# A change to a kernel

A Trainium2 kernel in Tile. Each change is traced through the code before it is run; then its result is given, and at the end why.

## The inputs

From the reference program:

~~~python
kernel_name = 'mk_recurrent_d4_jaxref_r8_ff26d2'
~~~

The reference program's inputs, by name, type and shape:

~~~text
L0_attn_x: float32 [2, 1024, 128]
L0_attn_Wq: float32 [128, 1024]
L0_attn_bq: float32 [1024]
L0_attn_Wk: float32 [128, 256]
L0_attn_bk: float32 [256]
L0_attn_Wv: float32 [128, 256]
L0_attn_bv: float32 [256]
L0_attn_Wo: float32 [1024, 128]
L0_attn_bo: float32 [128]
L0_ffn_Wr: float32 [128, 8]
L0_ffn_W1: float32 [8, 128, 512]
L0_ffn_b1: float32 [8, 512]
L0_ffn_W2: float32 [8, 512, 128]
L0_ffn_b2: float32 [8, 128]
L1_attn_W_K: float32 [16, 64, 128]
L1_attn_W_Q: float32 [16, 64, 128]
L1_attn_W_V: float32 [16, 64, 128]
L1_attn_W_O: float32 [128, 1024]
L1_ffn_Wr: float32 [128, 8]
L1_ffn_Wg: float32 [8, 128, 64]
L1_ffn_Wu: float32 [8, 128, 64]
L1_ffn_Wd: float32 [8, 64, 128]
L1_ffn_Sg: float32 [128, 128]
L1_ffn_Su: float32 [128, 128]
L1_ffn_Sd: float32 [128, 128]
L1_ffn_expert_bias: float32 [8]
L2_attn_w_qkv: float32 [128, 1536]
L2_attn_b_qkv: float32 [1536]
L2_attn_w_fc: float32 [512, 128]
L2_attn_b_fc: float32 [128]
L2_attn_gamma: float32 [128]
L2_attn_beta: float32 [128]
L2_ffn_w1_w: float32 [512, 128]
L2_ffn_w1_s: float32 [512]
L2_ffn_w2_w: float32 [512, 128]
L2_ffn_w2_s: float32 [512]
L2_ffn_h1_w: float32 [512, 512]
L2_ffn_h1_s: float32 [512]
L2_ffn_h2_w: float32 [512, 512]
L2_ffn_h2_s: float32 [512]
L2_ffn_w3_w: float32 [128, 512]
L2_ffn_w3_s: float32 [128]
L3_attn_Wq: float32 [128, 1024]
L3_attn_Wkv: float32 [128, 64]
L3_attn_null_kv: float32 [64]
L3_attn_Wout: float32 [1024, 128]
L3_ffn_Wr: float32 [128, 8]
L3_ffn_br: float32 [8]
L3_ffn_W1: float32 [8, 128, 512]
L3_ffn_b1: float32 [8, 512]
L3_ffn_W2: float32 [8, 512, 128]
L3_ffn_b2: float32 [8, 128]
~~~

## The kernel

This version passes the check below. Parts that the changes do not touch are left out, as marked.

~~~python
from contextlib import ExitStack
import concourse.bass as bass
import concourse.tile as tile
from concourse import mybir
from concourse._compat import with_exitstack
from concourse.masks import make_identity
F32 = mybir.dt.float32
F32R = mybir.dt.float32r
BF = mybir.dt.bfloat16
F16 = mybir.dt.float16
I32 = mybir.dt.int32
U32 = mybir.dt.uint32
AF = mybir.ActivationFunctionType
ALU = mybir.AluOpType
AX = mybir.AxisListType
# ... lines 16 to 18 left out
T = B * S
NT = T // 128
P = 128
BIG = 1.0e30
ORDER = ((0, 1, 2, 3), (4, 0, 5, 1, 6, 2, 7, 3))
def f(ap):
    return ap.bitcast(F32)
# ... lines 26 to 33 left out
class Arena:
# ... lines 35 to 45 left out
    def get(self, shape, dt=F32, at=None):
        n = 1
        for s in shape[1:]:
            n *= s
        words = n if dt in (F32, F32R, I32, U32) else (n + 1) // 2
        n = (words + 7) // 8 * 8
        slot = next(q for q in at or sorted(self.tiles)
                    if self.tiles[q][1] == (dt is F32R) and self.top[q] + n <= self.SLOTS[q])
        v = self.tiles[slot][0][:shape[0], self.top[slot]:self.top[slot] + words]
        self.top[slot] += n
        if dt is not F32:
            v = v.bitcast(dt)
        if len(shape) > 2:
            names = "abc"[:len(shape) - 1]
            v = v.rearrange(f"p ({' '.join(names)}) -> p {' '.join(names)}", **dict(zip(names[1:], shape[2:])))
        return v
    def pair(self, shape, at=None):
        return self.get(shape, F32R, at), self.get(shape, F32R, at)
class K:
    LAG = 1
    EARLY = 1.3
    def __init__(self, tc, ctx):
# ... lines 68 to 75 left out
        self.x, self.g = t("x", [P, NT, D]), t("g", [P, NT, D])
# ... lines 77 to 82 left out
        self.V = Ring([t(f"V{i}", [P, 8, P]) for i in range(3)])
# ... lines 84 to 92 left out
        self.ar = Arena(e("arena"))
# ... lines 94 to 105 left out
    def bank(self, n=512, p=P, kind="pj"):
        t = self.banks[kind].tile([P, 512], F32, name=kind, tag="bank")
        return t[:p, :n]
# ... lines 109 to 113 left out
    def consts(self):
        nc, const = self.nc, self.const
        self.ident = const.tile([P, P], F32, name="ident")
        make_identity(nc, self.ident)
        self.minus = const.tile([P, P], F32R, name="minus")
        nc.scalar.mul(self.minus, self.ident, -1.0)
        self.tri = const.tile([P, 512], BF, name="tri")
        nc.gpsimd.memset(self.tri, 0.0)
        nc.gpsimd.affine_select(out=self.tri[:, 384:512], in_=self.tri[:, 384:512], pattern=[[-1, P]],
                                compare_op=ALU.is_ge, fill=-BIG, base=0, channel_multiplier=1)
# ... lines 124 to 128 left out
        self.low = const.tile([P, 1], F32, name="low")
# ... lines 130 to 132 left out
        for par in range(2):
            for h in range(2):
                for o, v in ((0, -1.0), (4, 1.0)):
                    nc.gpsimd.affine_select(out=s[:, :, par, :], in_=s[:, :, par, :], pattern=[[-8, 4], [0, 64]],
                                            compare_op=ALU.not_equal, fill=v, base=-32 * par - 64 * h - o,
                                            channel_multiplier=1)
# ... lines 139 to 142 left out
        for o in range(4, 8):
            nc.gpsimd.affine_select(out=l[:, :, o], in_=l[:, :, o], pattern=[[-8, 16]],
                                    compare_op=ALU.not_equal, fill=1.0, base=-o, channel_multiplier=1)
        nc.vector.tensor_reduce(self.low, l, AX.XY, ALU.add)
# ... lines 147 to 150 left out
    def split_to(self, hi, lo, src, hi_eng="a", lo_eng="v"):
        nc = self.nc
        if hi_eng == "a":
            nc.scalar.copy(hi, src)
# ... lines 155 to 163 left out
    def spread(plan, thunks, n0, n1):
        total = sum(w for _, w in thunks) or 1
        done = 0.0
        for t, w in thunks:
            plan.setdefault(n0 + min(n1 - n0 - 1, int((done + w / 2) / total * (n1 - n0))), []).append((t, w))
            done += w
    @staticmethod
    def weave(main, *others):
        n = sum(s[1] for s in main) or 1
        st = [[0, 0.0, sum(s[1] for s in l) or 1] for l, _ in others]
# ... lines 174 to 183 left out
        for (l, _), q in zip(others, st):
# ... lines 185 to 188 left out
        st = self.sp.tile([P, 8, 6], F32, name="nst", bufs=1)
# ... lines 190 to 197 left out
    def layernorm(self, b, keep):
        nc, x, xT = self.nc, self.x, self.xT
        st = {}
        def half(c):
# ... lines 202 to 209 left out
            for i in range(4):
                nc.tensor.transpose(ps[:, i * P:(i + 1) * P], self.ln[:, i, :], self.ident)
            cols = slice(i0 * P, i0 * P + 512)
            self.split_to(xT[0][:, cols], xT[1][:, cols], ps)
        return [(lambda: half(0), 3), (lambda: half(1), 3)]
# ... lines 215 to 221 left out
    def q_pair(self, proj, low, rest):
        nc = self.nc
        QA = [self.QA.next() for _ in range(2)]
        QB = [self.QB.next() for _ in range(2)]
        def part(h):
            src = proj(h)
            A, B = QA[h], QB[h]
            nc.scalar.copy(A[0:64, 0, :], src[0:64])
            nc.scalar.copy(A[64:128, 1, :], src[64:128])
            if low:
                nc.scalar.copy(A[0:64, 1, :], src[64:128])
# ... lines 233 to 235 left out
            for p in range(2):
                r = slice(64 * p, 64 * p + 64)
                if rest == "t":
                    nc.tensor.matmul(src[r], self.minus[r, r], A[r, p, :], start=False, stop=True, skip_group_check=True)
                    nc.scalar.copy(B[0:64, p, :], src[r])
# ... lines 241 to 244 left out
    def k_one(self, KA, KB, proj):
        nc = self.nc
        def part(h):
            src = proj(h)
            cols = slice(h * 512, h * 512 + 512)
            nc.scalar.copy(KA[0:64, cols], src[0:64])
            nc.scalar.copy(KB[0:64, cols], src[0:64])
            nc.vector.tensor_tensor(KA[64:128, cols], src[0:64], f(KA[0:64, cols]), ALU.subtract)
        return [(lambda h=h: part(h), 1.8) for h in range(2)]
    def k_two(self, KA, KB, proj):
        nc = self.nc
        def part(h):
            src = proj(h)
            cols = slice(h * 512, h * 512 + 512)
            nc.scalar.copy(KA[0][0:64, cols], src[0:64])
            nc.scalar.copy(KA[1][64:128, cols], src[64:128])
# ... lines 261 to 265 left out
    def max_pass(self, QA, QB, KH, null=None):
        nc = self.nc
        M = self.sp.tile([P, 2, 8], F32, name="M")
        def one(i, par):
            k, r = KH[par]
            lhsT = QA[i // 4][r:r + 64, par, (i % 4) * P:(i % 4 + 1) * P]
            init = -BIG if null is None else null[0][:, par, i:i + 1]
            acc = M[:, par, i:i + 1]
            n = (i + 1) * P
            if n > 512:
# ... lines 276 to 278 left out
                nc.vector.tensor_reduce(m0, a, AX.X, ALU.max)
                if null is not None:
# ... lines 281 to 286 left out
            junk = self.sp.tile([P, 512], BF, name="junk", bufs=1)
            nc.vector.tensor_tensor_reduce(junk[:, :w], a, self.tri[:, 512 - w:512], 1.0, init,
                                           ALU.add, ALU.max, acc)
        st = {}
        def rows():
# ... lines 292 to 294 left out
            if null is not None:
# ... lines 296 to 300 left out
        def spread():
            t = self.bank(P, p=16)
            nc.tensor.transpose(t, f(st["r"]).rearrange("p r h i -> p (r h i)"), self.ident)
# ... lines 304 to 314 left out
        def weights():
            _, pn, sums, c = null
            t = self.bank(P, p=64)
            nc.tensor.transpose(t, st["N"], self.ident)
            NM = self.sp.tile([64, P], F32, name="NN", tag="NM")
            nc.vector.tensor_copy(NM, t)
            for par in range(2):
# ... lines 322 to 325 left out
                for half in range(2):
                    r0 = 64 * half + 32 * par + 8 * c
                    i0 = 8 * par + 4 * half
                    for r in (r0, r0 + 4):
                        nc.sync.dma_start(out=sums[r:r + 1, :].rearrange("o (i q) -> o i q", q=P), in_=NM[i0:i0 + 4])
        post = [] if null is None else [(parts, 1), (lambda: None, 1), (weights, 0.3)]
# ... lines 332 to 334 left out
    def attn_steps(self, c, pro, zT, SUM):
        nc = self.nc
        QA, QB, KA, KB, V, null = (pro[k] for k in ("QA", "QB", "KA", "KB", "V", "null"))
        shared = len(KA) == 1
        accs = [None, None]
        st = {}
        def scores(half, kc):
            o = max(0, P * kc - 512 * half)
            n = 512 - o
            kk = slice(kc * P, kc * P + P)
            p = st[half, kc] = self.pp.tile([P, 2, 512], F32, name="Pt")
            if shared and n <= 256:
                s = self.bank(2 * n, kind="sc").rearrange("p (h n) -> p h n", h=2)
                nc.tensor.matmul(s, KA[0][:, kk], QA[half][:, :, o:], start=True, stop=False)
                nc.tensor.matmul(s, KB[0][0:65, kk], QB[half][0:65, :, o:], start=False, stop=True)
                nc.scalar.activation(p[:, :, o:], s, AF.Exp, scale=0.125)
            else:
                for par in range(2):
                    s = self.bank(n, kind="sc")
                    nc.tensor.matmul(s, KA[par % len(KA)][:, kk], QA[half][:, par, o:], start=True, stop=False)
                    nc.tensor.matmul(s, KB[par % len(KB)][0:65, kk], QB[half][0:65, par, o:], start=False, stop=True)
                    nc.scalar.activation(p[:, par, o:], s, AF.Exp, scale=0.125)
            if kc >= 4 * half:
                nc.gpsimd.affine_select(out=p[:, :, o:o + P], in_=p[:, :, o:o + P], pattern=[[0, 2], [1, P]],
                                        compare_op=ALU.is_ge, fill=0.0, base=0, channel_multiplier=-1)
        def values(half, kc):
            order = ORDER[half]
            n = order.index(kc)
            if n == 0:
                st["z"] = self.acc.tile([P, 512], F32, name="z", tag="z")
                accs[half] = self.ap_.tile([P, 2, 512], F32, name="A")
            z, A, p = st["z"], accs[half], st[half, kc]
            o = max(0, P * kc - 512 * half)
            last = n == len(order) - 1
            for par in range(2):
                nc.tensor.matmul(z[64 * par:64 * par + 64, o:], V[par](kc), p[:, par, o:],
                                 start=(n == 0), stop=(last and null is None), skip_group_check=null is not None)
            if last and null is not None:
                nc.tensor.matmul(z, null[1], null[0][:, 512 * half:512 * half + 512],
                                 start=False, stop=True, skip_group_check=True)
            if last:
                nc.scalar.copy(zT[:, 512 * half:512 * half + 512], z)
            if n == 1:
                first = st[half, order[0]]
# ... lines 379 to 383 left out
        def sums():
            for half in range(2):
                for par in range(2):
                    r = 64 * half + 32 * par
                    nc.tensor.matmul(SUM[r:r + 32, :], self.E[:, 24 - 8 * c:56 - 8 * c], accs[half][:, par, :],
# ... lines 389 to 391 left out
        def step(n):
            if n < len(idx):
                scores(*idx[n])
            if n >= lag:
                values(*idx[n - lag])
# ... lines 397 to 399 left out
    def attn_finish(self, g, zT, SUM, Wo, bo, nsum):
        nc = self.nc
        st = {}
        def recip():
            R = self.pp.tile([P, 2, 512], F32, name="R", tag="Pt")
            if nsum is not None:
                nc.vector.tensor_tensor(R[:, 0, :], nsum, SUM, ALU.add)
            for q in range(4):
                cols = slice(q * P, q * P + P)
                nc.vector.reciprocal(R[:, 0, cols], (SUM if nsum is None else R[:, 0, :])[:, cols])
# ... lines 410 to 412 left out
            nc.vector.scalar_tensor_tensor(st["r"], R[:, 0, :], self.low, f(h), ALU.mult, ALU.subtract)
        def scale(half, c):
            rows = slice(64 * half, 64 * half + 64)
            cols = slice(512 * half, 512 * half + 512)
# ... lines 417 to 419 left out
        def proj(half, i):
            if i == 0:
                st["o"] = self.bank()
            for c in range(4):
                nc.tensor.matmul(st["o"][:, i * P:(i + 1) * P], zT[c][:, (4 * half + i) * P:(4 * half + i + 1) * P],
                                 Wo[:, c, :], start=(c == 0), stop=(c == 3))
            if i == 3:
                o = st["o"].rearrange("p (i d) -> p i d", d=P)
                s = self.s[:, 4 * half:4 * half + 4, :]
                if g == 1:
                    nc.vector.tensor_tensor(s, s, o, ALU.add)
                elif bo is not None:
                    nc.vector.tensor_tensor(s, o, bo.to_broadcast((P, 4, P)), ALU.add)
                else:
                    nc.scalar.copy(s, o)
        th = []
        for half in range(2):
            th += [(lambda h=half, c=c: scale(h, c), 0.4) for c in range(4)]
            th += [(lambda h=half, i=i: proj(h, i), 0.9) for i in range(4)]
        return [(recip, 2)], th
    def gate(self, b):
        nc = self.nc
        def half(h):
# ... lines 443 to 446 left out
        return [(lambda: half(0), 1), (lambda: half(1), 1)]
# ... lines 448 to 450 left out
    def prologue(self, n):
# ... lines 452 to 454 left out
        same = lambda i: i in self.jobs and self.jobs[i][0] is L
        if same(n + 1):
            prep = L.prep(*self.jobs[n + 1][1:])
            early = L.early(*self.jobs[n + 1][1:])
        if same(n + 2):
            load = [(lambda: L.load(*self.jobs[n + 2][1:]), 0)]
        return (p["k"] + p["m0"],
                p["q1"] + prep + p["m1"] + p["rows"] + (p["more"] or [(lambda: None, 1.5)]) + load + early + p["spread"])
    def job(self, n, side, after=([], [])):
# ... lines 464 to 470 left out
        self.zs.append(zT)
# ... lines 472 to 477 left out
    def logits(self, L, w, tiles, bias):
        nc, xT = self.nc, self.xT
        n = len(tiles)
        ps = self.bank(8 * n)
# ... lines 482 to 484 left out
        ps = ps.rearrange("p (n e) -> p n e", e=8)
        if bias is None:
            nc.vector.tensor_copy(L, ps)
        else:
            nc.vector.tensor_tensor(L, ps, bias.to_broadcast((P, n, 8)), ALU.add)
        return L
    def softmax8(self, p, L, m):
        nc = self.nc
        sh = tuple(L.shape)
        nc.vector.tensor_reduce(m[:, :, 0], L, AX.X, ALU.max)
        nc.vector.tensor_tensor(p, L, m.to_broadcast(sh), ALU.subtract)
        nc.scalar.activation(p, p, AF.Exp)
        nc.vector.tensor_reduce(m[:, :, 0], p, AX.X, ALU.add)
        nc.vector.reciprocal(m, m)
        nc.vector.tensor_tensor(p, p, m.to_broadcast(sh), ALU.mult)
    def top2(self, V, vals, hots, W, b):
        nc = self.nc
        sh = tuple(V.shape)
        for j in range(2):
            m, h = vals[j], hots[j]
            nc.vector.tensor_reduce(m[:, :, 0], V, AX.X, ALU.max)
            nc.vector.tensor_tensor(h, V, m.to_broadcast(sh), ALU.is_equal)
            nc.vector.tensor_tensor(h, h, self.prefer.to_broadcast(sh), ALU.mult)
            nc.vector.tensor_reduce(b[:, :, 0], h, AX.X, ALU.max)
            nc.vector.tensor_tensor(h, h, b.to_broadcast(sh), ALU.is_equal)
            if j == 0:
                nc.vector.scalar_tensor_tensor(W, h, -BIG, V, ALU.mult, ALU.add)
                V = W
        return vals, hots
class Layer0:
# ... lines 515 to 518 left out
    def begin(self):
        k, nc, ar = self.k, self.k.nc, self.k.ar
        Wq, bq, Wk, bk, Wv, bv, Wo, bo, rope = self.a
        self.cs = ar.get([P, 2, S], at="b")
        self.t, self.ts = (Ring([ar.get([P, 512], at="c") for _ in range(2)]) for _ in range(2))
# ... lines 524 to 533 left out
        nc.scalar.dma_start(out=self.bvb[:, 0, :], in_=row(bv).to_broadcast((P, 256)))
        nc.scalar.dma_start(out=self.bob[:, 0, :], in_=row(bo).to_broadcast((P, P)))
        self.bo = self.bob
    def load(self, b, c):
# ... lines 538 to 542 left out
        if kh is not None:
# ... lines 544 to 559 left out
    def prep(self, b, c):
        k = self.k
        r = self.raw.pop((b, c))
        th = []
        for n, ring in (("q", k.qw), ("k", k.kw), ("v", k.vw)):
            if n in r:
# ... lines 566 to 569 left out
                th.append((lambda n=n, w=w: k.split_to(*w, r[n], "a", "p"), 0.3))
# ... lines 571 to 578 left out
        st = {}
# ... lines 580 to 593 left out
        th, self.q = self.rotary(b, self.w["q"], self.bq[:, c:c + 1])
# ... lines 595 to 597 left out
    def prologue(self, b, c):
        k, nc = self.k, self.k.nc
        more = []
        if c % 4 == 0:
            V, wv = k.V.next(), self.w["v"]
            self.V = V
            def vproj(j):
# ... lines 605 to 609 left out
                nc.vector.tensor_tensor(V[:, 4 * j:4 * j + 4, :], ps.rearrange("p (i d) -> p i d", d=P),
                                        self.bvb[:, :, vc].to_broadcast((P, 4, P)), ALU.add)
            more = [(lambda j=j: vproj(j), 1.3) for j in range(2)]
# ... lines 613 to 616 left out
        if kh is not None:
# ... lines 618 to 621 left out
            if (b, c) == (0, 0):
                self.K = K
                q = [[k1[0], more[0], q[0], k2[0], self.q1, k1[1], more[1]], [q[1], k2[1]]]
                k2, more = [None] * 2, []
        if (b, c) != (0, 0):
            q = [[q[0]] + [t for t in k1[:1] if t], [q[1]] + [t for t in k1[1:] if t]]
        KA, KB = self.K
        m0, m1, rows, spread = k.max_pass(QA, QB, [(KA[0:64], 0)] * 2)
        V = self.V
        vs = [lambda kc: V[:, kc, 64 * (h % 2):64 * (h % 2) + 64] for p in range(2)]
        p = {"QA": QA, "QB": QB, "KA": [KA], "KB": [KB], "V": vs, "null": None, "k": q[0], "q1": q[1],
             "m0": m0, "m1": m1 + [t for t in k2 if t], "rows": rows, "spread": spread, "more": more}
        if kh is not None:
            self.K = K
        return p
class Layer1:
    bo = None
    def __init__(self, k, WK, WQ, WV, WO):
# ... lines 640 to 642 left out
        self.raw, self.w, self.V, self.wos = {}, {}, {}, {}
    def begin(self):
        k, ar = self.k, self.k.ar
        ar.renew("bc", True)
        ar.renew("e", False)
        self.KA = [ar.get([P, S], F32R) for _ in range(2)] + k.KA
        self.KB = [ar.get([P, S], F32R) for _ in range(2)] + k.KB
# ... lines 650 to 663 left out
    def prep(self, b, c):
# ... lines 665 to 668 left out
        def qk():
            ps = k.bank(256)
            nc.tensor.transpose(ps[:, 0:P], r["q"], k.ident)
            nc.tensor.transpose(ps[:, P:256], r["k"], k.ident)
            k.split_to(*wq, ps[:, 0:P])
            k.split_to(*wk, ps[:, P:256])
        th = [(qk, 0.6)]
        if "v" in r:
            wv = self.w["v"] = k.vw.next()
            def v():
                ps = k.bank(256)
                for j in range(2):
                    nc.tensor.transpose(ps[:, j * P:(j + 1) * P], r["v"][:, j, :], k.ident)
                k.split_to(*wv, ps)
            th.append((v, 0.6))
        if c % 4 == 0:
            w = self.wos[b, c // 4] = k.wo.next()
            def o():
                ps = k.bank()
                for i in range(4):
                    nc.tensor.transpose(ps[:, i * P:(i + 1) * P], self.won[:, i * P:(i + 1) * P], k.ident)
                nc.scalar.copy(w.rearrange("p c d -> p (c d)"), ps)
            th.append((o, 0.8))
# ... lines 692 to 698 left out
    def prologue(self, b, c):
        k, nc = self.k, self.k.nc
        more = []
        if c % 2 == 0:
            V2 = self.V[b, c], self.V[b, c + 1] = k.V.next(), k.V.next()
            wv = self.w["v"]
            def vproj(j):
# ... lines 706 to 710 left out
                for n in range(2):
                    nc.scalar.copy(V2[n][:, 2 * j:2 * j + 2, :], ps[:, :, n * P:(n + 1) * P])
            more = [(lambda j=j: vproj(j), 0.7) for j in range(4)]
        QA, QB, q = k.q_pair(k.proj(b, self.w["q"]), False, "v")
        s = 2 * (c % 2)
        KA, KB = self.KA[s:s + 2], self.KB[s:s + 2]
        kth = k.k_two(KA, KB, k.proj(b, self.w["k"]))
        m0, m1, rows, spread = k.max_pass(QA, QB, [(KA[0][0:64], 0), (KA[1][64:128], 64)])
        V = self.V[b, c]
        vs = [lambda kc, p=p: V[:, kc, 64 * p:64 * p + 64] for p in range(2)]
        return {"QA": QA, "QB": QB, "KA": KA, "KB": KB, "V": vs, "null": None, "k": [q[0]] + kth,
                "q1": [q[1]], "m0": m0, "m1": m1, "rows": rows, "spread": spread, "more": more}
class Layer3:
# ... lines 724 to 727 left out
    def begin(self):
        k, nc, ar = self.k, self.k.nc, self.k.ar
# ... lines 730 to 735 left out
        self.pn = Ring([ar.get([6, S], F32R, at="b") for _ in range(2)])
        self.nsums = Ring([ar.get([P, 512], at="c") for _ in range(2)])
# ... lines 738 to 743 left out
        nc.sync.dma_start(out=nb[:, 0, :], in_=null_kv.rearrange("(o d) -> o d", o=1).to_broadcast((P, 64)))
        for c in range(4):
# ... lines 746 to 748 left out
            nc.vector.tensor_tensor(t, t, nb.to_broadcast((P, 4, 64)), ALU.mult)
            nc.vector.tensor_reduce(raw[:, P + 4 * c:P + 4 * c + 4], t, AX.X, ALU.add)
# ... lines 751 to 776 left out
    def prologue(self, b, c):
        k, nc = self.k, self.k.nc
        kth = []
        if c == 0:
            self.K = KA, KB = k.KA[b], k.KB[b]
            kth = k.k_one(KA, KB, k.proj(b, tuple(t[:, 0:P] for t in self.wk)))
            V, sn = self.V, self.sn = k.V.next(), self.sn
            w = tuple(t[:, 64:144] for t in self.wk)
            def vproj(j):
# ... lines 786 to 789 left out
                nc.scalar.copy(V[:, 4 * j:4 * j + 4, 0:64], ps[:, :, 0:64])
# ... lines 791 to 795 left out
        KA, KB = self.K
        V, sn = self.V, self.sn
# ... lines 798 to 801 left out
        vs = [lambda kc: V[:, kc, 0:64] for p in range(2)]
        return {"QA": QA, "QB": QB, "KA": [KA], "KB": [KB], "V": vs, "null": (pn, self.nv), "k": [q[0]] + kth,
                "q1": [q[1]], "m0": m0, "m1": m1, "rows": rows, "spread": spread, "more": []}
class Ffn1:
    def __init__(self, k, Wr, Wg, Wu, Wd, Sg, Su, Sd, bias):
        self.k, self.a = k, (Wr, Wg, Wu, Wd, Sg, Su, Sd, bias)
    def begin(self):
        k, nc, ar = self.k, self.k.nc, self.k.ar
        Wr, Wg, Wu, Wd, Sg, Su, Sd, bias = self.a
        ar.renew("af", True)
        ar.renew("dg", False)
# ... lines 813 to 818 left out
        self.h = [ar.get([P, 512], at="de") for _ in range(5)]
        self.th = Ring([ar.get([P, 512], at="de") for _ in range(2)])
        ar.reset(m)
        raw = [ar.get([P, 5, P], at="d") for _ in range(2)]
        s, wr = ar.get([40, 4, 2, 64], at="d"), ar.get([P, 8], at="d")
        def loads():
# ... lines 825 to 829 left out
            nc.sync.dma_start(out=self.bias[:, 0, :], in_=bias.rearrange("(o d) -> o d", o=1).to_broadcast((P, 8)))
# ... lines 831 to 833 left out
            for par in range(2):
                for h in range(2):
                    nc.gpsimd.affine_select(out=s[:, :, par, :], in_=s[:, :, par, :], pattern=[[-2, 4], [0, 64]],
                                            compare_op=ALU.not_equal, fill=1.0, base=-par - 32 * h,
                                            channel_multiplier=1)
            nc.gpsimd.memset(f(self.rT), 0.0)
        def splits():
# ... lines 841 to 843 left out
            nc.scalar.copy(self.selE, s.rearrange("p c r m -> p c (r m)"))
        return [(loads, 1), (lambda: None, 3), (splits, 3)]
    def batch(self, b):
        k, nc = self.k, self.k.nc
        st = {}
        S8, S1 = [self.small[:, j] for j in range(4)], [self.tiny[:, j].rearrange("p (n o) -> p n o", o=1) for j in range(8)]
        xT, rT = k.xT, self.rT
        def route():
            L = k.logits(S8[0], self.wr, range(8 * b, 8 * b + 8), self.bias)
# ... lines 853 to 859 left out
            nc.vector.tensor_tensor(h1, h1, p1.to_broadcast((P, 8, 8)), ALU.mult)
            nc.vector.tensor_tensor(h2, h2, e.to_broadcast((P, 8, 8)), ALU.mult)
            nc.vector.tensor_tensor(h1, h1, h2, ALU.add)
            st["rw"] = h1
        def spread(c):
            t = k.bank(p=8)
            for i in range(4):
                nc.tensor.transpose(t[:, i * P:(i + 1) * P], st["rw"][:, 4 * c + i, :], k.ident)
            nc.scalar.copy(rT[0:8, :], t)
# ... lines 869 to 891 left out
        th = [(route, 2)]
# ... lines 893 to 895 left out
class Layer2:
    def __init__(self, k, attn, ffn):
        self.k, self.a, self.w = k, attn, ffn
    def first_weights(self):
        k, nc, ar = self.k, self.k.nc, self.k.ar
        w1_w, w1_s, w2_w, w2_s, h1_w, h1_s, h2_w, h2_s, w3_w, w3_s = self.w
        W = self.W = {}
# ... lines 903 to 906 left out
        self.stage = Ring([ar.get([P, 512], at="f") for _ in range(2)])
        self.ta, self.tt = (Ring([ar.get([P, 256], at="g") for _ in range(2)]) for _ in range(2))
        th = []
# ... lines 910 to 915 left out
        th.append((scales, 0))
# ... lines 917 to 919 left out
    def transposed(self, pair, src, dst):
        k, nc = self.k, self.k.nc
        st = {}
# ... lines 923 to 925 left out
        def turn():
            b = k.bank()
            for i in range(4):
                nc.tensor.transpose(b[:, i * P:(i + 1) * P], st["t"][:, i, :], k.ident)
# ... lines 930 to 932 left out
        th = []
# ... lines 934 to 937 left out
    def begin(self, pool):
# ... lines 939 to 942 left out
        W = self.W
# ... lines 944 to 947 left out
        W["b"], W["bfc"], W["fc"] = t("bqk", [1, 1024]), t("bfc", [1, P]), k.V.next()[0:64]
        W["vT"], W["bv"] = t("wvT", [P, 4, P]), t("bvT", [P, 4])
        W["ones"], W["onesr"] = t("ones1", [P, 1]), t("onesr", [1, P])
        self.gam, self.bet = t("gam", [P, 1, P]), t("bet", [P, 1, P])
        self.xn, self.o = k.V.next(), k.s
        self.G, self.srow, self.U, self.u = t("G", [P, P + 1]), t("srow", [1, P]), t("U", [P, 512]), t("u", [1, 512])
        self.am, self.A, self.AT = t("am", [P, 4, 1]), t("A", [P, 4, 64]), k.V.next()[0:64, 0:4, :].rearrange("p a b -> p (a b)")
# ... lines 955 to 957 left out
        def loads():
# ... lines 959 to 962 left out
            nc.scalar.dma_start(out=self.gam[:, 0, :], in_=row(gamma).to_broadcast((P, P)))
            nc.scalar.dma_start(out=self.bet[:, 0, :], in_=row(beta).to_broadcast((P, P)))
            nc.scalar.dma_start(out=W["bv"], in_=b_qkv[1024:1536].rearrange("(c p) -> p c", p=P))
            nc.gpsimd.memset(W["ones"], 1.0)
            nc.gpsimd.memset(W["onesr"], 1.0)
        def values():
            b = k.bank()
            for c in range(4):
                nc.tensor.transpose(b[:, c * P:(c + 1) * P], qkv[:, 1024 + c * P:1024 + (c + 1) * P], k.ident)
            nc.scalar.copy(W["vT"].rearrange("p c d -> p (c d)"), b)
        return [(loads, 0)], self.hidden("h2", h2_w, 4) + self.hidden("w3", w3_w, 1), [(values, 1)]
    def attn(self, b):
        k, nc, W = self.k, self.k.nc, self.W
        st = {}
# ... lines 977 to 982 left out
        def gram():
# ... lines 984 to 987 left out
            for i in range(8):
                mm(ps[:, P:P + 1], xn[:, i, :], W["ones"], start=(i == 0), stop=(i == 7))
            for i in range(8):
                mm(sr, W["ones"], xn[:, i, :], start=(i == 0), stop=(i == 7))
            nc.scalar.copy(self.G, ps)
            nc.scalar.copy(self.srow, sr)
        def keys():
# ... lines 995 to 999 left out
            nc.scalar.copy(self.U, ps)
            ps = k.bank(p=1)
            mm(ps, G[:, P:P + 1], W["k"], start=True, stop=True)
            nc.vector.scalar_tensor_tensor(self.u, bk, float(S), ps, ALU.mult, ALU.add)
        def scores():
# ... lines 1005 to 1013 left out
            nc.vector.tensor_reduce(m[:, :, 0], v, AX.X, ALU.max)
            nc.vector.tensor_tensor(A, v, m.to_broadcast(sh), ALU.subtract)
            nc.scalar.activation(A, A, AF.Exp, scale=0.125)
            nc.vector.tensor_reduce(m[:, :, 0], A, AX.X, ALU.add)
            nc.vector.reciprocal(m, m)
            nc.vector.tensor_tensor(A, A, m.to_broadcast(sh), ALU.mult)
        def fold():
            ps = k.bank(p=64)
            for c in range(4):
                nc.tensor.transpose(ps[:, c * P:(c + 1) * P], self.A[:, c, :], k.ident)
            AT = self.AT
            nc.scalar.copy(AT, ps)
# ... lines 1026 to 1029 left out
            nc.scalar.copy(self.U, ps)
        def fold2():
# ... lines 1032 to 1038 left out
            nc.scalar.copy(self.Wf, ps)
# ... lines 1040 to 1043 left out
            nc.scalar.copy(self.bb, ps)
# ... lines 1045 to 1057 left out
        def affine():
            nc.gpsimd.tensor_tensor(self.o, self.o, self.gam.to_broadcast((P, 8, P)), ALU.mult)
            nc.gpsimd.tensor_tensor(self.o, self.o, self.bet.to_broadcast((P, 8, P)), ALU.add)
# ... lines 1061 to 1068 left out
    def ffn(self, c):
# ... lines 1070 to 1072 left out
        st = {}
# ... lines 1074 to 1107 left out
        def turn():
            ps = k.bank(256, kind="sc")
            for i in range(2):
                nc.tensor.transpose(ps[:, i * P:(i + 1) * P], st["t"][:, i * P:(i + 1) * P], k.ident)
# ... lines 1112 to 1115 left out
class Moe:
# ... lines 1117 to 1120 left out
    def begin(self):
        k, nc, ar = self.k, self.k.nc, self.k.ar
# ... lines 1123 to 1125 left out
        self.rows, self.wt = ar.get([P, NT, 2], U32, at="g"), ar.get([P, NT, 2], at="g")
# ... lines 1127 to 1130 left out
        self.b2e = ar.get([P, P], at="dg")
        m = ar.mark()
        self.X, self.xt, self.Y = ar.get([P, nt, P], at="de"), ar.pair([P, w]), ar.get([P, nt, P], at="e")
        self.h = [ar.get([P, 2, w], at="de") for _ in range(2)]
        self.t = None if self.gelu else Ring([ar.get([P, w], at="c") for _ in range(2)])
        ends = [ar.mark()]
        ar.reset(m)
        route = self.route()
        ends.append(ar.mark())
        ar.reset(m)
        self.y = Ring([ar.get([P, P]) for _ in range(4)])
        self.cb = Ring([ar.get([P, 4, P]) for _ in range(2)])
        self.ct = ar.get([P, 512])
        ar.reset(*ends)
        pause = lambda w: (lambda: None, w)
        th = [(self.load_biases, 0), pause(3), (self.biases, 1)] + route
        th += [(lambda: self.weights(0), 0.5), (lambda: self.split(), 0.5), (lambda: self.gather(0), 1)]
        for u in range(8):
            th += [pause(2), (self.turn, 1)]
            if u < 7:
                th.append((lambda u=u: self.gather(u + 1), 1))
            th.append(pause(1))
            th += [(lambda u=u, c=c: self.up(u, c), 1 if self.gelu else 0.6) for c in (2, 3, 0, 1)]
            if self.gelu:
                th.append((self.act, 1))
            th.append(pause(2 if self.gelu else 1))
# ... lines 1157 to 1159 left out
        return th + [(lambda: None, 2)] + [(lambda i=i: self.combine(i), 1.5) for i in range(0, NT, 4)]
    def consts(self):
        nc, ar = self.k.nc, self.k.ar
        g = lambda shape, dt=F32: ar.get(shape, dt, at="g")
        C = self.C = {"iota": g([P, P], F16), "tok": g([P, NT]), "ones": g([P, P], BF), "tri": g([P, P], BF)}
        m = ar.mark()
        io, it = ar.get([P, P], I32), ar.get([P, NT], I32)
        ar.reset(m)
        nc.gpsimd.iota(io, pattern=[[1, P]], base=0, channel_multiplier=0)
        nc.vector.tensor_copy(C["iota"], io)
        nc.gpsimd.iota(it, pattern=[[P, NT]], base=0, channel_multiplier=1)
        nc.vector.tensor_copy(C["tok"], it)
        nc.vector.memset(C["ones"], 1.0)
        nc.gpsimd.affine_select(out=C["tri"], in_=C["ones"], pattern=[[1, P]], compare_op=ALU.is_ge, fill=0.0,
                                base=0, channel_multiplier=-1)
    def load_biases(self):
        self.k.nc.sync.dma_start(out=self.w1n[0:32, 0:P], in_=self.b1.rearrange("e (c p) -> (e c) p", p=P))
    def biases(self):
        k, nc = self.k, self.k.nc
        t = self.w1n[0:32, 0:P]
        ps = k.bank(32)
        nc.tensor.transpose(ps, t, k.ident[:32, :32])
# ... lines 1182 to 1184 left out
    def weights(self, e):
# ... lines 1186 to 1188 left out
        nc.sync.dma_start(out=self.b2e, in_=self.b2[e].rearrange("(o d) -> o d", o=1).to_broadcast((P, P)))
    def split(self):
        self.k.split_to(*self.w1, self.w1n)
    def gather(self, u):
        nc = self.k.nc
        for j in range(self.nt):
            ix = self.idx[:, self.nt * u + j:self.nt * u + j + 1]
            nc.gpsimd.indirect_dma_start(out=self.X[:, j, :], out_offset=None, in_=self.k.xd,
                                         in_offset=bass.IndirectOffsetOnAxis(ap=ix, axis=0))
    def turn(self):
        k, nc = self.k, self.k.nc
        for j0, m in ((0, 4), (4, 1)) if self.gelu else ((0, 3),):
            ps = k.bank(m * P)
            for j in range(m):
                nc.tensor.transpose(ps[:, j * P:(j + 1) * P], self.X[:, j0 + j, :], k.ident)
# ... lines 1204 to 1226 left out
        ps = k.bank(P)[:n]
# ... lines 1228 to 1237 left out
    def combine(self, i0):
        k, nc = self.k, self.k.nc
        acc = self.cb.next()
        for i in range(i0, i0 + 4):
            y = [self.y.next() for _ in range(2)]
# ... lines 1243 to 1249 left out
    def running_count(self, H, q, e):
        nc, C = self.k.nc, self.C
        t = self.k.bank(NT * q)
        nc.tensor.matmul(t, C["ones"], H.rearrange("p i q -> p (i q)"), start=True, stop=True)
        a = self.k.bank(NT * q)
        nc.tensor.matmul(a, C["tri"], H.rearrange("p i q -> p (i q)"), start=True, stop=True)
        t = t.rearrange("p (i q) -> p i q", q=q)
        nc.vector.memset(e[0][:, 0, :], 0.0)
        nc.vector.tensor_copy(e[0][:, 1:, :], t[:, :NT - 1, :])
        d, s = 1, 0
        while d < NT:
            nc.vector.tensor_copy(e[1 - s][:, :d, :], e[s][:, :d, :])
            nc.vector.tensor_tensor(e[1 - s][:, d:, :], e[s][:, d:, :], e[s][:, :NT - d, :], ALU.add)
# ... lines 1263 to 1265 left out
    def invert(self, slot):
        k, nc, C, ar = self.k, self.k.nc, self.C, self.k.ar
        n = 8 * self.nt
        si, lo = ar.get([P, NT, 2], I32), ar.get([P, NT, 2], I32)
        lf, hf = ar.get([P, NT, 2]), ar.get([P, NT, 2])
        Ls, Rs = Ring([ar.get([P, P], F16) for _ in range(4)]), Ring([ar.get([P, n], F16) for _ in range(4)])
        st = {}
        def digits():
            nc.vector.tensor_copy(si, slot)
            nc.vector.tensor_scalar(lo, si, 127, None, ALU.bitwise_and)
            nc.vector.tensor_scalar(si, si, 7, None, ALU.arith_shift_right)
            nc.vector.tensor_copy(lf, lo)
            nc.vector.tensor_copy(hf, si)
        def hot(i):
            st[i] = []
            for j in range(2):
                L, R = Ls.next(), Rs.next()
                nc.vector.tensor_scalar(L, C["iota"], lf[:, i, j:j + 1], None, ALU.is_equal)
                nc.vector.tensor_scalar(R, C["iota"][:, :n], hf[:, i, j:j + 1], C["tok"][:, i:i + 1],
                                        ALU.is_equal, ALU.mult)
                st[i].append((L, R))
        def step(i):
            if i < NT:
                hot(i)
            if i == 1:
                st["p"] = k.bank(n)
            if i:
                for j, (L, R) in enumerate(st.pop(i - 1)):
                    nc.tensor.matmul(st["p"], L, R, start=(i + j == 1), stop=(i == NT and j == 1))
        def out():
            nc.vector.tensor_copy(self.idx, st["p"])
        return [(digits, 1)] + [(lambda i=i: step(i), 0.6) for i in range(NT + 1)] + [(out, 0.5)]
    def pick(self, r, t, hots, V):
        nc = self.k.nc
        for j in range(2):
            nc.vector.tensor_tensor(t, hots[j], V[j] if isinstance(V, (list, tuple)) else V, ALU.mult)
            nc.vector.tensor_reduce(r[:, :, j], t, AX.X, ALU.add)
    def finish_route(self, slot, keep, s):
        nc = self.k.nc
        nc.vector.tensor_tensor(self.rows, slot, keep, ALU.mult)
        nc.vector.tensor_scalar(s, slot, -16383.0, None, ALU.add)
        nc.vector.tensor_tensor(s, s, keep, ALU.mult)
        nc.vector.tensor_scalar(s, s, 16383.0, None, ALU.add)
    def bases(self, ei, ef):
        nc = self.k.nc
        nc.gpsimd.iota(ei, pattern=[[self.nt * P, 8]], base=-1, channel_multiplier=0)
        nc.vector.tensor_copy(ef, ei)
        return ef.to_broadcast((P, NT, 8))
    def route(self):
        k, nc, ar = self.k, self.k.nc, self.k.ar
        G = lambda: ar.get([P, NT, 8])
        one = lambda: ar.get([P, NT, 1])
        two = lambda: ar.get([P, NT, 2])
        L, p, h, W, t = G(), G(), (G(), G()), G(), G()
        z, v, bb = one(), (one(), one()), one()
        H = ar.get([P, NT, 2, 8], BF)
        e = [ar.get([P, NT, 16]) for _ in range(2)]
        rank, keep, slot, sd = two(), two(), two(), two()
        wr, wrn = ar.pair([P, 8]), ar.get([P, 8])
        bias = None if self.br is None else ar.get([P, 1, 8])
        ei, ef = ar.get([P, 1, 8], I32), ar.get([P, 1, 8])
        st = {}
        def begin():
            nc.sync.dma_start(out=wrn, in_=self.Wr)
            if bias is not None:
                nc.sync.dma_start(out=bias[:, 0, :], in_=self.br.rearrange("(o d) -> o d", o=1).to_broadcast((P, 8)))
            k.split_to(*wr, wrn, "v")
        def scores():
            k.logits(L, wr, range(NT), bias)
            k.softmax8(p, L, z)
        def best():
            k.top2(p, v, h, W, bb)
        th = [(begin, 1), (lambda: None, 3), (scores, 2), (best, 3)]
        if self.gelu:
            def weights():
                nc.vector.tensor_tensor(z, v[0], v[1], ALU.add)
                nc.vector.reciprocal(z, z)
                for j in range(2):
                    nc.vector.tensor_tensor(self.wt[:, :, j:j + 1], v[j], z, ALU.mult)
                    nc.vector.tensor_copy(H[:, :, j, :], h[j])
            def count():
                cnt = self.running_count(H.rearrange("p i k e -> p i (k e)"), 16, e)
                cnt = cnt.rearrange("p i (k e) -> p i k e", k=2)
                self.pick(rank, t, h, [cnt[:, :, j, :] for j in range(2)])
                nc.vector.tensor_scalar(keep, rank, 320.5, None, ALU.is_lt)
                self.pick(slot, t, h, self.bases(ei, ef))
                nc.vector.tensor_tensor(slot, slot, rank, ALU.add)
                nc.vector.tensor_scalar(slot[:, :, 1], slot[:, :, 1], 320.0, None, ALU.add)
                nc.vector.tensor_tensor(self.wt, self.wt, keep, ALU.mult)
                self.finish_route(slot, keep, sd)
# ... lines 1356 to 1392 stand in the diff
            ps = k.bank(P)
            nc.tensor.matmul(ps, self.C["ones"], H[:, :, 0, :], start=True, stop=True)
            nc.vector.tensor_reduce(left[:, 0, :], ps.rearrange("p (i e) -> p e i", e=8), AX.X, ALU.add)
            nc.vector.tensor_scalar(left, left, -1.0, cap + 0.5, ALU.mult, ALU.add)
        def count():
            cnt = self.running_count(H.rearrange("p i k e -> p i (k e)"), 16, e)
            cnt = cnt.rearrange("p i (k e) -> p i k e", k=2)
            nc.vector.tensor_tensor(t, cnt[:, :, 1, :], left.to_broadcast((P, NT, 8)), ALU.is_lt)
            nc.vector.tensor_tensor(eq, eq, t, ALU.mult)
            nc.vector.tensor_tensor(gt, gt, eq, ALU.add)
            nc.vector.tensor_copy(H2, gt)
        def places():
            pos = self.running_count(H2, 8, [x[:, :, :8] for x in e])
            nc.vector.tensor_tensor(pos, pos, self.bases(ei, ef), ALU.add)
            self.pick(keep, t, h, gt)
            self.pick(slot, t, h, pos)
# ... lines 1409 to 1417 stand in the diff
    import numpy as np
    d = 64
    inv = (1.0 / np.float32(10000.0) ** (np.arange(0, d, 2, dtype=np.float32) / np.float32(d))).astype(np.float32)
    ang = inv[:, None] * np.arange(S, dtype=np.float32)[None, :]
    c, s = np.cos(ang).astype(np.float32), np.sin(ang).astype(np.float32)
    return np.stack([np.concatenate([c, c, c, c]), np.concatenate([-s, s, -s, s])])
@with_exitstack
def recurrent_kernel(ctx, tc, a, rope, out):
    nc = tc.nc
    k = K(tc, ctx)
    ar = k.ar
    names = lambda p, n: [a[f"{p}_{q}"] for q in n.split()]
    L0 = Layer0(k, *names("L0_attn", "Wq bq Wk bk Wv bv Wo bo"), rope)
    L1 = Layer1(k, *names("L1_attn", "W_K W_Q W_V W_O"))
    L2 = Layer2(k, names("L2_attn", "w_qkv b_qkv w_fc b_fc gamma beta"),
                names("L2_ffn", "w1_w w1_s w2_w w2_s h1_w h1_s h2_w h2_s w3_w w3_s"))
    L3 = Layer3(k, *names("L3_attn", "Wq Wkv null_kv Wout"))
    w = names("L0_ffn", "Wr W1 b1 W2 b2")
    F0 = Moe(k, True, w[0], None, *w[1:])
    F1 = Ffn1(k, *names("L1_ffn", "Wr Wg Wu Wd Sg Su Sd expert_bias"))
    F3 = Moe(k, False, *names("L3_ffn", "Wr br W1 b1 W2 b2"))
    k.start({16 * i + 8 * b + c: (L, b, c) for i, L in enumerate((L0, L1, L3)) for b in range(B) for c in range(8)})
    plan = {}
    run = lambda th: [s[0]() for s in th]
    put = lambda n, th: plan.setdefault(n, []).extend(th)
    def ready(n):
        L, b, c = k.jobs[n]
        L.load(b, c)
        th = L.prep(b, c) + L.early(b, c)
        L.load(b, c + 1)
        first, second = k.prologue(n)
        return th + first, second
    def jobs(n0, n1, after=lambda n: k.prologue(n + 1)):
        for n in range(n0, n1):
            if n == n1 - 1:
                k.job(n, plan.get(n, []), after(n))
            else:
                k.job(n, plan.get(n, []), k.prologue(n + 1))
    xin = a["L0_attn_x"].rearrange("b s d -> (b s) d")
    for h in range(4):
        nc.sync.dma_start(out=k.x[:, 4 * h:4 * h + 4, :], in_=tokens(xin[512 * h:512 * h + 512]))
    steps = k.open_steps()
    L0.begin()
    run(k.layernorm(0, True))
    first = F0.begin()
    k.weave(sum(ready(0), []), (k.layernorm(1, True) + first[:5], 1.0))
    k.spread(plan, first[5:], 0, 11)
    put(11, k.gate(0))
    put(12, k.layernorm(0, False))
    jobs(0, 15)
    L1.begin()
    put(15, F1.begin())
    k.spread(plan, F1.batch(0), 16, 22)
    put(17, k.gate(1) + k.layernorm(1, False))
    k.spread(plan, F1.batch(1), 22, 30)
    put(25, k.gate(0) + k.layernorm(0, True))
    jobs(15, 16, lambda n: ready(16))
    jobs(16, 31)
    put(31, L2.first_weights())
    jobs(31, 32, lambda n: ([], []))
    f = [L2.ffn(c) for c in range(8)]
    k.weave(f[0][0] + f[0][1] + f[1][0], (k.carry + k.fin + k.gate(1), 1.3))
    k.carry = k.fin = []
    steps.close()
    with k.tc.tile_pool(name="l2", bufs=1) as pool:
        loads, hidden, values = L2.begin(pool)
        run(loads)
        run(hidden)
        k.weave(f[0][2] + f[1][1] + f[0][3], (k.layernorm(1, True) + values, 1.3))
        for c in range(2, 9):
            if c % 4 == 2:
                b = c // 4
                first, last = L2.attn(b)
                n = len(first) // 2
            side = first[:n] if c % 4 == 2 else first[n:] if c % 4 == 3 else []
            more = []
            if c % 4 == 0:
                more = []
            main = (f[c][0] if c < 8 else []) + f[c - 1][2] + (f[c][1] if c < 8 else []) + f[c - 1][3]
            k.weave(main, (side, 1.2), (more, 1.2))
# ... lines 1498 to 1502 left out
    for th in ready(32):
        run(th)
    o = out.rearrange("b s d -> (b s) d")
    def store(b):
        def half(h):
            i = 8 * b + 4 * h
            nc.sync.dma_start(out=tokens(o[i * P:i * P + 512]), in_=k.x[:, i:i + 4, :])
        return [(lambda: half(0), 0), (lambda: half(1), 0)]
# ... lines 1511 to 1551 left out
~~~

## The check

Each version is built for the chip and then run in the instruction-level simulator with its race detector on. The run must end, and the outputs must be finite and agree with the reference within bounds. A version can fail by a data race, a semaphore race, a deadlock, NaN or inf, wrong values, a read of memory that it has not written, or a refusal by the build. The simulator fills memory that was never written with NaN and refuses most reads of bytes that still belong to an earlier tile. Tile gives a tile its slot at its first write; tiles of one tag take their slots in the order in which the code first writes them, while other ready work may be reordered; a deadlock over slots is found when the kernel is built.

## Change 1, to the kernel above

~~~diff
--- before.py
+++ after.py
@@ -1356,37 +1356,60 @@
             return th + [(weights, 1), (lambda: None, 1), (count, 5)] + self.invert(sd)
         cap = 308.0
         M, V, gt, eq = G(), G(), G(), G()
-        cur = [ar.get([P, 1, 8], I32) for _ in range(3)]
-        pw = ar.get([P, 30, 8], I32)
-        cmp, H2 = ar.get([P, NT, 8], BF), ar.get([P, NT, 8], BF)
-        n, ok, left = ar.get([P, 8]), ar.get([P, 1, 8], I32), ar.get([P, 1, 8])
+        VT, same, dg = ar.get([P, P]), ar.get([P, P], BF), ar.get([P, P], I32)
+        cand, low, more, ends, pw = (ar.get([P, n], I32) for n in (3, 1, 1, 16, 45))
+        pw = pw.rearrange("p (r j) -> p r j", j=3)
+        ok, tot, half, eye = ar.get([P, 3]), ar.get([P, 1]), ar.get([P, 2]), ar.get([P, 2, 8])
+        junk, cb, ones = ar.get([P, P], BF), ar.get([P, 3], BF), ar.get([P, P])
+        thr = ar.get([P, 1, 8], I32)
+        H2 = ar.get([P, NT, 8], BF)
+        left = ar.get([P, 1, 8])
         def values():
             nc.vector.tensor_tensor(M, h[0], h[1], ALU.add)
             nc.vector.tensor_tensor(V, p, M, ALU.mult)
             nc.vector.tensor_scalar(M, M, -1.0, None, ALU.add)
             nc.vector.tensor_tensor(V, V, M, ALU.add)
-            nc.vector.memset(cur[0], 0)
-            for b in range(30):
-                nc.gpsimd.memset(pw[:, b, :], 1 << b)
-            st["a"] = cur[0]
-        def bit(b):
-            a = st["a"]
-            cand = cur[1]
-            nc.vector.tensor_tensor(cand, a, pw[:, b:b + 1, :], ALU.add)
-            nc.vector.tensor_tensor(cmp, V, f(cand).to_broadcast((P, NT, 8)), ALU.is_ge)
-        def tried(b):
-            a = st["a"]
-            nxt = cur[2] if a is cur[0] else cur[0]
-            ps = k.bank(P)
-            nc.tensor.matmul(ps, self.C["ones"], cmp.rearrange("p i e -> p (i e)"), start=True, stop=True)
-            nc.vector.tensor_reduce(n, ps.rearrange("p (i e) -> p e i", e=8), AX.X, ALU.add)
-            nc.vector.tensor_scalar(ok[:, 0, :], n, cap - 0.5, float(1 << b), ALU.is_gt, ALU.mult)
-            nc.vector.tensor_tensor(nxt, a, ok, ALU.add)
-            st["a"] = nxt
+            nc.gpsimd.iota(dg, pattern=[[-1, P]], base=P, channel_multiplier=1)
+            nc.vector.tensor_scalar(dg, dg, 7, None, ALU.bitwise_and)
+            nc.vector.tensor_scalar(same, dg, 0.0, None, ALU.is_equal)
+            nc.gpsimd.memset(ones, 1.0)
+            nc.gpsimd.memset(low, 0)
+            for r in range(15):
+                for j in range(3):
+                    nc.gpsimd.memset(pw[:, r, j:j + 1], (j + 1) << (28 - 2 * r))
+        def turned():
+            ps = st["b"] = k.bank()
+            nc.tensor.transpose(ps[:, 0:P], V.rearrange("p i e -> p (i e)"), k.ident)
+            nc.scalar.copy(VT, ps[:, 0:P])
+        def tries(r):
+            nc.vector.tensor_tensor(cand, low.to_broadcast((P, 3)), pw[:, r, :], ALU.add)
+            for j in range(3):
+                nc.vector.tensor_scalar(junk, VT, f(cand[:, j:j + 1]), None, ALU.is_ge, ALU.add,
+                                        accum_out=cb[:, j:j + 1])
+        def digit(r):
+            ps = st["b"][:, P + 4 * r:P + 4 * r + 3]
+            nc.tensor.matmul(ps, same, cb, start=True, stop=True)
+            nc.vector.tensor_scalar(ok, ps, cap - 0.5, None, ALU.is_gt, ALU.add, accum_out=tot)
+            nc.vector.tensor_scalar(more, tot, float(1 << (28 - 2 * r)), None, ALU.mult)
+            nc.vector.tensor_tensor(low, low, more, ALU.add)
+            if r < 14:
+                tries(r + 1)
+        def threshold():
+            nc.vector.tensor_scalar(ends[:, 0:1], low, 0xffff, None, ALU.bitwise_and)
+            nc.vector.tensor_scalar(ends[:, 1:2], low, 16, None, ALU.arith_shift_right)
+            nc.vector.tensor_copy(half, ends[:, 0:2])
+            for j in range(2):
+                nc.vector.tensor_scalar(eye[:, j, :], k.ident[:, 0:8], half[:, j:j + 1], None, ALU.mult)
+        def shared():
+            ps = st["b"][:, 256:272]
+            nc.tensor.matmul(ps, ones, eye.rearrange("p j e -> p (j e)"), start=True, stop=True)
+            nc.vector.tensor_copy(ends[:, 0:8], ps[:, 0:8])
+            nc.vector.tensor_scalar(ends[:, 8:16], ps[:, 8:16], 65536.0, None, ALU.mult)
+            nc.vector.tensor_tensor(thr[:, 0, :], ends[:, 0:8], ends[:, 8:16], ALU.add)
         def parts():
-            thr = f(st["a"]).to_broadcast((P, NT, 8))
-            nc.vector.tensor_tensor(gt, V, thr, ALU.is_gt)
-            nc.vector.tensor_tensor(eq, V, thr, ALU.is_equal)
+            t8 = f(thr).to_broadcast((P, NT, 8))
+            nc.vector.tensor_tensor(gt, V, t8, ALU.is_gt)
+            nc.vector.tensor_tensor(eq, V, t8, ALU.is_equal)
             nc.vector.tensor_copy(H[:, :, 0, :], gt)
             nc.vector.tensor_copy(H[:, :, 1, :], eq)
         def places_left():
@@ -1409,9 +1432,10 @@
             for j in range(2):
                 nc.vector.tensor_tensor(self.wt[:, :, j:j + 1], v[j], keep[:, :, j:j + 1], ALU.mult)
             self.finish_route(slot, keep, sd)
-        th.append((values, 1))
-        for b in range(29, -1, -1):
-            th += [(lambda b=b: bit(b), 0.5), (lambda b=b: tried(b), 0.5)]
+        th += [(values, 1), (lambda: None, 1), (turned, 0.5), (lambda: tries(0), 1)]
+        for r in range(15):
+            th.append((lambda r=r: digit(r), 1.5))
+        th += [(threshold, 0.5), (lambda: None, 0.5), (shared, 0.5)]
         pause = (lambda: None, 1)
         return (th + [(parts, 1), pause, (places_left, 1), (count, 3), pause, (places, 4)] + self.invert(sd))
 def rope_table():
~~~

### Trace

1. The diff, hunk by hunk.
 - Allocations: `cur` (3), the old `pw` [P,30,8], `cmp` and `n` go. New arena views are `VT`, `same` (BF), `dg`, `cand/low/more/ends/pw` (I32, widths 3, 1, 1, 16, 45), `ok`, `tot`, `half`, `eye`, `junk` (BF), `cb` (BF, [P,3]), `ones` and `thr`.
 - `values`: builds the mod-8 mask `same`, the ones matrix, `low` and 45 constants.
 - `turned`: one bank from `k.bank()` is kept in `st["b"]`; V is transposed into columns 0:128 and copied to `VT`.
 - `tries`/`digit`: 15 rounds. Counts go to `cb`, the matmul goes to columns 128+4r .. 128+4r+3, and `low` is updated.
 - `threshold`/`shared`: low is split into 16-bit halves, spread by an F32 matmul into columns 256:272, and rebuilt in `thr`.
 - `parts`: reads `thr`. The thunk list is replaced.

2. Layout. `T = B * S` and V is [P, NT, 8]. The store covers 8 tiles per batch, so NT is 16 and (i e) is 128. The transpose is [128,128] F32 with the F32 `ident`, giving VT[8i+e, p] = V[p,i,e]. A count along the free dimension is then per tile and expert, at most 128, which bf16 holds exactly. Closed by `pw`/`VT` having exactly NT*8 = 128 partitions.

3. Mask. `iota(dg, pattern=[[-1, P]], base=P, channel_multiplier=1)` gives 128 + p - j, from 1 (p=0, j=127) to 255. `bitwise_and` 7 is zero exactly where p and j agree mod 8. The matmul with `same` as stationary gives each partition j the total for expert j%8. The mask is correct.

4. Search values. At r=0, `low` is 0 and the candidates are 1, 2, 3 << 28. At r=7 the shift is 14; at r=14 it is 0. Is the integer add exact? The Trainium skill's Vector engine page says integers are exact only below 2^24.
 Near 2^30 the fp32 spacing is 64. At r=12 the update adds tot*16 by the same rule as the candidates, so it lands on a tested candidate. The result is a threshold that was tested, with the granularity of the removed bitwise search. Non-selected entries of V are -1, below every candidate. Closed.

5. Rebuild. `low & 0xffff` is at most 65535 and `low >> 16` at most 0x3fff. `eye` keeps rows 0..7, so the ones matmul returns half[e] in every partition. The high half times 65536 is exact in fp32, and the sum equals `low`. `ends[:, 0:2]` is read into `half` before `shared` overwrites it, and Tile orders that. Closed.

6. PSUM. `st["b"]` stays live from `turned` to `shared`. Could that starve the bank tag? `invert` holds `st["p"]` over steps 1..16 in the same way, and the two holdings do not overlap because `invert` follows. The bank count is left out, so nothing more can be claimed. Within the bank, each matmul has start=True. The PSUM page of the Trainium skill says that clears bits of the bank, not data. Columns 0:128 are copied to `VT` before `tries(0)`, on which digit 0 depends. The last digit uses columns 184..186, below 256. No fault here.

7. Arena shapes. Each new view goes through `get`, which is printed whole:
 `words = n if dt in (F32, F32R, I32, U32) else (n + 1) // 2`
 `v = self.tiles[slot][0][:shape[0], self.top[slot]:self.top[slot] + words]`
 `v = v.bitcast(dt)`
 For `same` and `junk`, n=128, words=64, and the bitcast gives 128 columns. For `H2`, n=128 gives 64 words, then 128 elements, then [P,16,8]. For `cand` (I32) words=3, so 3 columns; `pw` has 45 words, rearranged to 15 x 3.
 For `cb`, n=3 and words=(3+1)//2=2. Two fp32 words bitcast to bf16 are 4 elements. Is anything trimmed back to 3? With `len(shape) > 2` false for a 2-D shape, the next line is `return v`. So `cb` is [128,4], not [128,3]. Every 16-bit shape visible in the surrounding code with numbers ([P,P], [P,NT,2,8], [P,NT,8]) has an even count; `cb` is the first odd one.

8. Use of `cb`. `tries` writes `cb[:, j:j+1]` for j = 0, 1, 2. Column 3 is never written under this name. Then
 `ps = st["b"][:, P + 4 * r:P + 4 * r + 3]`
 `nc.tensor.matmul(ps, same, cb, start=True, stop=True)`
 The output has 3 columns and the moving operand, passed unsliced, has 4. The TensorE page of the Trainium skill has one output column per streamed column of the moving operand, so the output and moving shapes disagree at r=0 and at all 15 rounds. This is fixed at build time and independent of schedule. A builder that compares shapes refuses it. One that did not would stream column 3, bytes this route never writes.

9. Accumulator dtype. `accum_out=cb[:, j:j+1]` is a bf16 destination for an add reduction. The visible accumulations (`acc` in `max_pass`, the removed `n`) go to F32. The check names low-precision accumulation as a builder refusal; no line near `tries` is seen to permit it. Numerically 128 fits, so only a refusal could arise. That is a second possible refusal, met earlier in the trace than the matmul. `tot` in `digit` is F32 and raises no such question.

10. Remaining places. `low.to_broadcast((P, 3))` matches `pw[:, r, :]`. `f(cand[:, j:j+1])` is a [P,1] fp32 scalar. gpsimd touches only SBUF. `f(thr).to_broadcast((P, NT, 8))` has the old shape. Space: the new set is 728 words against 416, so 312 words or 1248 bytes more. The slot limits are left out and the sum cannot be formed. The removed names `cur`, `cmp` and `n` have no visible later use.

11. Weighing. The arithmetic, mask and PSUM columns hold. The certain fault is the 4-wide `cb` against the 3-wide `ps`, on every schedule; the bf16 `accum_out` is a further possible refusal. Both are met while the kernel is built. A read of the unwritten fourth column would be the outcome only if no shape comparison exists. The forecast is a refusal by the build.

Verdict before the run: the build refuses it (chance of passing: 8 in 100).

### Result

The version was refused by the build.

~~~text
AssertionError: matmul output free dimension mismatch: expected 4 (rhs free dimension), but got 3
  line 473, in job: self.weave(steps, (back, self.EARLY), (side, 1.0))
  line 181, in weave: l[q[0]][0]()
  line 1437, in <lambda>: th.append((lambda r=r: digit(r), 1.5))
  line 1391, in digit: nc.tensor.matmul(ps, same, cb, start=True, stop=True)
~~~

## Trying a fix

Steps 7 and 8 of the trace found this fault. The message's 4 is the width of the unsliced `cb`, which `get` rounds up to two fp32 words; its 3 is the width of `ps`. The rhs has to name only the three columns that `tries` writes.

~~~diff
--- before.py
+++ after.py
@@ -1389,5 +1389,5 @@
         def digit(r):
             ps = st["b"][:, P + 4 * r:P + 4 * r + 3]
-            nc.tensor.matmul(ps, same, cb, start=True, stop=True)
+            nc.tensor.matmul(ps, same, cb[:, 0:3], start=True, stop=True)
             nc.vector.tensor_scalar(ok, ps, cap - 0.5, None, ALU.is_gt, ALU.add, accum_out=tot)
             nc.vector.tensor_scalar(more, tot, float(1 << (28 - 2 * r)), None, ALU.mult)
~~~

The slice gives the matmul three moving columns, all written by `tries`, and leaves the padding unread. It adds no storage. The build already traced the arena views and the bf16 `accum_out` before it reached `digit`. Still untested are the accumulated `tot`, the integer rebuild in `shared`, and the bank held over 15 rounds, which may strain the slots. The arithmetic recounts well, so a pass is likelier than a second fault. Chance of passing: 80 in 100.

The patched version passed the check.

The run confirms that the three-column operand builds and that `tot`, the rebuild in `shared` and the bank held over 15 rounds pass the check; it was not run on a chip. The patch cures the fault for the check, adds no order and gives up no part of the change. Another place to mend is the allocation of `cb`, which stays four columns wide, so another whole use of it beside a three-column operand would meet the same mismatch.

## Why change 1 failed

The rule that output and rhs free sizes must agree comes from the message; the width of the view comes from the code, since `v.bitcast(dt)` exposes the padding element and a two-dimensional shape is not trimmed. Before the change the rhs in `tried` was `cmp`, [P, NT, 8] in bf16: 128 elements, an even count, against the 128 columns of `k.bank(P)`.

On a chip. The build refuses this version, so no program exists and nothing reaches a chip.

The trace in hindsight. The forecast was right, by the right cause. Step 7 computed the width 4 and step 8 set it against the 3-column output.

Step 9 is false in "The check names low-precision accumulation as a builder refusal". The check as printed names only a refusal by the build and says nothing of accumulator dtypes. Step 1 gives the matmul's columns as 128+4r .. 128+4r+3; read inclusively, as the ranges of steps 5 and 6 are, that is one column too many, since the slice ends before `P + 4 * r + 3` and its last column is 128+4r+2.

The patched version keeps the bf16 `accum_out` of step 9, so that doubt is settled: the build accepts it. Steps 6 and 10 left the bank count and slot limits open; the patched version holds the same bank and takes the same arena space, and it passed.

To carry over. When a change asks an allocator that rounds 16-bit sizes up to whole 4-byte words for an odd element count, work out the width of the view it returns and compare it with every operand used whole beside it, here a matmul's rhs against its sliced output.
